# A change to a kernel

A Trainium2 kernel in raw Bass. Each change is traced through the code before it is run; then its result is given, and at the end why.

## The inputs

From the reference program:

~~~python
kernel_name = 'mk_hybrid_d1_jaxref_r4_7b71c8'
~~~

The reference program's inputs, by name, type and shape:

~~~text
L0_attn_a_x: float32 [8, 512, 256]
L0_attn_a_qkv_w: float32 [768, 256]
L0_attn_a_qkv_b: float32 [768]
L0_attn_a_out_w: float32 [256, 256]
L0_attn_a_out_b: float32 [256]
L0_attn_b_Wq: float32 [256, 256]
L0_attn_b_Wk: float32 [256, 256]
L0_attn_b_Wv: float32 [256, 256]
L0_attn_b_Wo: float32 [256, 256]
L0_ffn_Wq: float32 [256, 256]
L0_ffn_routers: float32 [255, 256]
L0_ffn_leaf_keys: float32 [256, 256]
L0_ffn_leaf_values: float32 [256, 256]
L0_ffn_Wout_w: float32 [256, 256]
L0_ffn_Wout_b: float32 [256]
~~~

## The kernel

This version passes the check below. Parts that the changes do not touch are left out, as marked.

~~~python
from contextlib import ExitStack
import numpy as np
import concourse.bass as bass
from concourse import mybir
F32 = mybir.dt.float32
BF16 = mybir.dt.bfloat16
ALU = mybir.AluOpType
ACT = mybir.ActivationFunctionType
AX_X = mybir.AxisListType.X
P = 128
BATCH, T, D = 8, 512, 256
HEADS = 16
DH = D // HEADS
PAIRS = DH // 2
TILES = T // P
KC = D // P
LEVELS = 8
LEAVES = 2 ** LEVELS
NODES = LEAVES - 1
EPS = 1e-5
THETA = 10000.0
SCALE = float(DH) ** -0.5
MASKED = -1e30
DMA = 16
GROUP = 4
GROUPS = HEADS // GROUP
COLS = 32
VALUE = DH + 1
QUERY_PARTS = (0, 0, 0, 1, 1, 2)
KEY_PARTS = (0, 1, 2, 0, 1, 0)
SPLITS = len(QUERY_PARTS)
SPLIT_ROWS = SPLITS * DH
SHIFT_ROW = SPLIT_ROWS
STACK_ROWS = SPLIT_ROWS + 1
STEPS = GROUPS * TILES
SLOTS = STEPS * GROUP
GROUP_SLOTS = SLOTS // GROUPS
LEAD = 24
SHIFT_LAG = 2
MIX_LAG = 8
OUT_LAG = MIX_LAG + 1
TURN_LAG = MIX_LAG + 4
RING = 4
SCORE_BANKS = 3
PHASES = 2 * BATCH
AHEAD = 3
FINISH = (
    ("bias_input", 0, (), 1), ("bias_input", 1, (), 3),
    ("turn_attended", 0, (18,), 19), ("turn_attended", 1, (19,), 20),
    ("project_out", 0, (21, 22), 23), ("project_out", 1, (23, 24), 25),
    ("moments", 0, (), 24), ("moments", 1, (), 26), ("spread", 0, (), 27),
    ("normalize", 0, (), 29), ("normalize", 1, (), 30),
    ("turn_normed", 0, (31,), 32), ("turn_normed", 1, (32,), 33),
    ("gates", 0, (34, 35), 36), ("gates", 1, (36, 37), 38),
    ("leaves", 0, (), 40), ("leaves", 1, (), 42), ("leaves", 2, (), 44), ("leaves", 3, (), 46), ("leaves", 4, (), 48),
    ("turn_leaves", 0, (50,), 51), ("turn_leaves", 1, (51,), 52),
    ("mix", 0, (53, 54), 55), ("mix", 1, (55, 56), 57),
)
PREPARE_PLAIN = (
    ("moments", 0, (), 0), ("moments", 1, (), 1), ("spread", 0, (), 2), ("normalize", 0, (), 4), ("normalize", 1, (), 5),
    ("turn_normed", 0, (6,), 7), ("turn_normed", 1, (7,), 8),
    ("heads_k", 0, (9, 10), 11), ("heads_k", 1, (11, 12), 13),
    ("heads_q", 0, (13, 14), 15), ("heads_q", 1, (15, 16), 17),
    ("high_k", 0, (), 11), ("rest_k", 0, (), 12), ("middle_k", 0, (), 13), ("low_k", 0, (), 14),
    ("high_k", 1, (), 13), ("rest_k", 1, (), 14), ("middle_k", 1, (), 15), ("low_k", 1, (), 16),
    ("high_q", 0, (), 15), ("rest_q", 0, (), 16), ("middle_q", 0, (), 17), ("low_q", 0, (), 18),
    ("high_q", 1, (), 17), ("rest_q", 1, (), 18), ("middle_q", 1, (), 19), ("low_q", 1, (), 20),
    ("values", 0, (SLOTS + 2, SLOTS + 3), SLOTS + 4), ("values", 1, (SLOTS + 4, SLOTS + 5), SLOTS + 6),
)
PREPARE_CAUSAL = (
    ("moments", 0, (), 0), ("moments", 1, (), 1), ("spread", 0, (), 2), ("normalize", 0, (), 4), ("normalize", 1, (), 5),
    ("turn_normed", 0, (6,), 7), ("turn_normed", 1, (7,), 8),
    ("heads_k", 0, (9, 10), 11), ("heads_k", 1, (11, 12), 13),
    ("products_k", 0, (), 12), ("products_k", 1, (), 12), ("products_k", 2, (), 14), ("products_k", 3, (), 14),
    ("heads_q", 0, (13, 14), 15), ("heads_q", 1, (15, 16), 17),
    ("rotate_k", 0, (), 17), ("rotate_k", 1, (), 17), ("high_k", 0, (), 18), ("high_k", 1, (), 18),
    ("products_q", 0, (), 18), ("products_q", 1, (), 18), ("products_q", 2, (), 19), ("products_q", 3, (), 19),
    ("rest_k", 0, (), 19), ("rest_k", 1, (), 20), ("middle_k", 0, (), 20), ("middle_k", 1, (), 21),
    ("low_k", 0, (), 21), ("low_k", 1, (), 22),
    ("rotate_q", 0, (), 24), ("rotate_q", 1, (), 24), ("high_q", 0, (), 25), ("high_q", 1, (), 25),
    ("rest_q", 0, (), 26), ("rest_q", 1, (), 27), ("middle_q", 0, (), 27), ("middle_q", 1, (), 28),
    ("low_q", 0, (), 28), ("low_q", 1, (), 29),
    ("values", 0, (SLOTS + 2, SLOTS + 3), SLOTS + 4), ("values", 1, (SLOTS + 4, SLOTS + 5), SLOTS + 6),
)
PREPARE_FIRST = (
    ("moments", 0), ("spread", 0), ("normalize", 0), ("moments", 1), ("spread", 1), ("normalize", 1),
# ... lines 87 to 91 left out
FINISH_LAST = (
# ... lines 93 to 99 left out
LEAF_LEVELS = ((0, 1, 2, 3), (4, 5), (6,), (7,), (7,))
BANK_STEPS = ("turn_attended", "project_out", "turn_normed", "gates", "turn_leaves", "mix", "heads_k", "heads_q",
              "values")
PLAIN_DMAS, CAUSAL_DMAS = 2 * SPLITS, 4 * SPLITS
EVENTS = (
    "scores_full", "max_done", "shift_full", "shift_row", "shift_sent0", "shift_sent1", "keyed_full",
    "exp_done", "causal_done", "mixed_done", "out_ready", "out_turned", "inverse_done", "attended",
    "moments_done", "spread_done", "variance", "rstd", "normed", "turned_full", "turned", "added_full",
    "x_ready", "biased", "gates_full", "gates", "level_done", "heads_full", "raw_ready", "product_done",
# ... lines 109 to 111 left out
def causal(n):
    return n >= PHASES - AHEAD or (n >= AHEAD and n % 2 == AHEAD % 2)
def element(n):
    if n >= PHASES - AHEAD:
        return n - PHASES + BATCH
    return n if n < AHEAD else (n - AHEAD) // 2 + (0 if causal(n) else AHEAD)
def alone(n):
    return n < 0 or n >= PHASES
def tiles(i, n):
    return range(2 * i, 2 * i + 2) if alone(n) else range(TILES)
def work_of(n):
    if n > 0:
        yield from ((m_slots, slot, step, i, n - 1) for step, i, m_slots, slot in FINISH)
    for m in (n, n + 1):
        if 0 < m < PHASES:
            for step, i, m_slots, slot in PREPARE_CAUSAL if causal(m) else PREPARE_PLAIN:
                if slot // SLOTS == n + 1 - m:
                    yield tuple(s % SLOTS for s in m_slots), slot % SLOTS, step, i, m
def schedule(n):
    due = {}
    for _, slot, step, i, m in sorted(work_of(n), key=lambda w: w[1]):
        due.setdefault(slot, []).append((step, i, m))
    return due
def matmul_schedule(n):
    due = {}
    for slots, _, step, i, m in sorted(work_of(n), key=lambda w: w[1]):
        for part, slot in enumerate(slots):
            due.setdefault(slot, []).append((step, i, m, part))
    return due
def score_unit(n, slot):
    n, unit = n + (slot + LEAD) // SLOTS, (slot + LEAD) % SLOTS
    return n, unit, unit // 16, unit % 16 // TILES, unit % TILES
def score_bank(n, unit):
    return (unit + n % 2) % SCORE_BANKS
def units_since(n, unit):
    before = [(p, u) for p in (n - 1, n) for u in range(SLOTS) if (p, u) < (n, unit)]
    return next(i for i, (p, u) in enumerate(reversed(before)) if score_bank(p, u) == score_bank(n, unit))
def shift_due(n, unit):
    return unit % 16 == SHIFT_LAG and 16 < n * SLOTS + unit < PHASES * SLOTS + 16
def out_due(n, slot):
    if slot % GROUP_SLOTS == (GROUP_SLOTS - GROUP + TURN_LAG) % GROUP_SLOTS and (n > 0 or slot >= TURN_LAG):
        return (slot // GROUP_SLOTS - (1 if TURN_LAG >= GROUP else 0)) % GROUPS
    return None
def work_banks():
    uses = [(step, i, 0, -1) for step, i in PREPARE_FIRST if step in BANK_STEPS]
    for n in range(PHASES + 1):
        for slot in range(-LEAD if n == 0 else 0, SLOTS if n < PHASES else 0):
            if shift_due(*score_unit(n, slot)[:2]):
                uses.append(("turn_max", n, slot))
            if slot >= 0:
                if out_due(n, slot) is not None:
                    uses.append(("turn_out", n, slot))
# ... lines 164 to 168 left out
    def __init__(self):
        self.n = dict.fromkeys(EVENTS, 0)
        self.last_read = {}
    def add(self, event, times=1):
        self.n[event] += times
    def some(self, event, back=0):
        return self.n[event] > back
    def of(self, event, back=0):
        return self.n[event] - back
    def next(self, event):
        self.add(event)
        return self.of(event)
def build(nc, x, w, out):
    with ExitStack() as ctx:
        def sb(name, shape, dt=F32):
            return ctx.enter_context(nc.sbuf_tensor(name, shape, dt))
        def bank(name, shape):
            return ctx.enter_context(nc.psum_tensor(name, shape, F32))
        def sem(name):
            return ctx.enter_context(nc.semaphore(name))
# ... lines 189 to 193 left out
        cosine = sb("cosine", [P, T])
        sine = sb("sine", [P, T])
        ident = sb("ident", [P, P])
        ident_b = sb("ident_b", [P, P], BF16)
        mask_b = sb("mask_b", [P, T], BF16)
        minus_half = sb("minus_half", [P, TILES])
        x_in = sb("x_in", [P, TILES, D])
# ... lines 201 to 205 left out
        q_stack = [sb(f"q_stack{s}", [P, HEADS, T], BF16) for s in range(2)]
        k_stack = [sb(f"k_stack{s}", [P, HEADS, T], BF16) for s in range(2)]
        v_flat = [sb(f"v_ones{s}", [P, TILES * HEADS * VALUE + COLS - VALUE]) for s in range(2)]
        def values_of(s):
            return v_flat[s][:, 0:TILES * HEADS * VALUE].rearrange("p (t h d) -> p t h d", t=TILES, h=HEADS)
# ... lines 211 to 214 left out
        scratch = sb("scratch", [P, 5, 1024])
        probs = [sb(f"probs{i}", [P, GROUP, T]) for i in range(RING)]
        out_raw = [sb(f"out_raw{i}", [P, T]) for i in range(2)]
        neg_max = [sb(f"neg_max{i}", [P, TILES, GROUP], BF16) for i in range(2)]
        shift_both = sb("shift_rows", [COLS + GROUP, T], BF16)
        shift_rows = [shift_both[COLS * i:COLS * i + GROUP, :] for i in range(2)]
        inverse = sb("inverse", [P, TILES, GROUP])
        moments = sb("moments", [P, TILES, 6])
        spread = sb("spread", [P, TILES, 2])
        variance = sb("variance", [P, TILES])
        rstd = sb("rstd", [P, TILES])
        def tiles_of(i):
            return scratch[:, i, :].rearrange("p (t n) -> p t n", t=TILES)
        def halves_of(i):
            return scratch[:, i, :].rearrange("p (c n) -> p c n", c=2)
        def staged(i, n):
            room = (x_kept, x_causal)[i // 2][:, 2 * (i % 2):2 * (i % 2) + 2, :].rearrange("p t n -> p (t n)")
            return room[:, 0:KC * n].rearrange("p (k n) -> p k n", k=KC)
# ... lines 233 to 236 left out
        def rest_of(which, m):
            return halves_of(1) if which == "q" and not causal(m) else halves_of(4)
        ps_max = [bank(f"ps_max{i}", [P, T]) for i in range(SCORE_BANKS)]
# ... lines 240 to 242 left out
        bank_of = {use: ps_work[i] for use, i in work_banks().items()}
        def by_tile(bank):
            return bank[:, :].rearrange("p (t n) -> p t n", t=2)
        def by_head(bank):
            return bank[:, :].rearrange("p (q j c) -> p q j c", q=TILES, j=GROUP)
        def as_rows(bank):
            return bank[0:GROUP, 0:T // 2].bitcast(BF16)
        on = {name: sem(name) for name in EVENTS}
        first_loaded = sem("first_loaded")
        fold_loaded = sem("fold_loaded")
        rest_loaded = sem("rest_loaded")
        zeroed = sem("zeroed")
        constants = sem("constants")
        rounded = sem("rounded")
        ones_made = sem("ones_made")
        ones_set = sem("ones_set")
        fold_full = sem("fold_full")
        leaf_sum = sem("leaf_sum")
        folded = sem("folded")
        FIRST = ("a_k", "a_q", "a_v", "a_k_bias", "a_q_bias", "a_v_bias")
        FOLD = ("ffn_q", "routers", "leaf_values", "ffn_o", "ffn_bias")
        REST = ("a_o", "b_q", "b_k", "b_v", "b_o", "a_o_bias", "cosine", "sine")
# ... lines 265 to 281 left out
        def program(core, steps, opening, closing):
            def phase(n):
                due = schedule(n)
                for slot in range(SLOTS):
                    core(n, slot)
                    for step, i, m in due.get(slot, ()):
                        if step in steps:
                            steps[step](m, i, n, bank_of.get((step, i, m, n)))
            for step, i in PREPARE_FIRST:
                if step in steps:
                    steps[step](0, i, -1, bank_of.get((step, i, 0, -1)))
            opening()
            for n in range(PHASES):
                phase(n)
            closing()
            for step, i in FINISH_LAST:
                if step in steps:
                    steps[step](PHASES - 1, i, PHASES, bank_of.get((step, i, PHASES - 1, PHASES)))
# ... lines 300 to 303 left out
        def kept(m):
            return x_kept if m < PHASES - 2 else x_moved if m < PHASES - 1 else x_plain
        @block.sync
        def _(sp):
            count = Count()
            def one(tensor, e):
                return tensor[e].rearrange("(t p) d -> p t d", p=P)
# ... lines 311 to 317 left out
                    sp.wait_ge(on["x_ready"], count.of("x_ready"))
                    sp.nop(nofuse=True)
                sp.dma_start(x_again[:, :, :], one(x, element(m))).then_inc(on["x_again"], DMA)
            def core(n, slot):
                if slot == 0:
                    if n > 0:
                        count.add("keyed_full", SLOTS)
                    else:
                        load_x(1)
                if slot == 10 and n + 2 < PHASES and not causal(n + 2):
                    load_x(n + 2)
                if slot == 40 and not causal(n):
                    load_again(n)
# ... lines 331 to 340 left out
            def stack_high(which):
                def step(m, i, n, bank):
                    count.add("high")
                    if i == 0:
                        return
                    if count.some("keyed_full"):
                        sp.wait_ge(on["keyed_full"], count.of("keyed_full"))
                        sp.nop(nofuse=True)
                    sp.wait_ge(on["high"], count.of("high"))
                    sp.nop(nofuse=True)
                    stack(m, which, 0)
                return step
            def stack_middle(which):
                def step(m, i, n, bank):
                    count.add("middle")
                    if i == 1:
                        sp.wait_ge(on["middle"], count.of("middle"))
                        sp.nop(nofuse=True)
                        stack(m, which, 1)
                return step
            def stack_low(which):
                def step(m, i, n, bank):
                    count.add("low")
                    if i == 1:
                        sp.wait_ge(on["low"], count.of("low"))
                        sp.nop(nofuse=True)
                        stack(m, which, 2)
                return step
            def normalize(m, i, n, bank):
                count.add("normed")
# ... lines 371 to 403 left out
                                 x_causal[:, some[0]:some[-1] + 1, :]).then_inc(on["stored"], DMA)
                    count.add("stored")
            def opening():
                pass
            sp.sem_inc(on["stored"], DMA)
            count.add("stored")
            load_x(0)
# ... lines 411 to 416 left out
            program(core, dict(high_k=stack_high("k"), middle_k=stack_middle("k"),
                                          low_k=stack_low("k"), high_q=stack_high("q"),
                                          middle_q=stack_middle("q"), low_q=stack_low("q"),
                                          normalize=normalize, project_out=project_out, mix=mix),
                    opening, opening)
            sp.wait_ge(on["stored"], count.of("stored") * DMA)
        @block.gpsimd
        def _(pool):
            count = Count()
            for t in (ident, mask_b):
                pool.memset(t[:, :], 0.0).then_inc(zeroed, 1)
            pool.memset(minus_half[:, :], -0.5).then_inc(zeroed, 1)
            for s in range(2):
                pool.memset(v_flat[s][:, TILES * HEADS * VALUE:], 0.0).then_inc(zeroed, 1)
                pool.memset(values_of(s)[:, :, :, DH:VALUE], 1.0).then_inc(constants, 1)
            pool.wait_ge(zeroed, 5)
            pool.affine_select(out=ident[:, :], in_=ident[:, :], compare_op=ALU.not_equal, fill=1.0, base=0,
# ... lines 434 to 438 left out
            pool.wait_ge(ones_made, 1)
            for s in range(2):
                pool.dma_start(k_stack[s][SHIFT_ROW:STACK_ROWS, :, :], ones).then_inc(ones_set, DMA)
            def send_shift(n, slot):
                n, unit, g, _, _ = score_unit(n, slot)
                if not shift_due(n, unit):
                    return
                n, g = (n, g - 1) if g else (n - 1, GROUPS - 1)
                pool.wait_ge(on["shift_row"], count.next("shift_row"))
                pool.nop(nofuse=True)
                sent = on["shift_sent0"] if g % 2 == 0 else on["shift_sent1"]
                pool.dma_start(q_stack[n % 2][SHIFT_ROW:STACK_ROWS, GROUP * g:GROUP * (g + 1), :],
                               shift_rows[g % 2]).then_inc(sent, DMA)
            def core(n, slot):
                send_shift(n, slot)
                step, r = slot // 4, slot % 4
                if r == 3:
                    count.add("exp_done", GROUP)
                    if causal(n):
                        kb = step % TILES
                        tile = probs[step % RING][:, :, P * kb:P * kb + P]
                        pool.wait_ge(on["exp_done"], count.of("exp_done"))
                        pool.nop(nofuse=True)
                        pool.affine_select(out=tile, in_=tile, compare_op=ALU.is_ge, fill=0.0, base=0,
                                           pattern=[[0, GROUP], [1, P]], channel_multiplier=-1)\
                            .then_inc(on["causal_done"], 1)
# ... lines 465 to 480 left out
            def normalize(m, i, n, bank):
                count.add("normed")
# ... lines 483 to 497 left out
            def heads(m, i, n, bank):
                if not causal(m):
                    count.add("raw_ready")
            def rotate(m, i, n, bank):
                if causal(m):
                    count.add("rotated")
# ... lines 504 to 511 left out
                return step
            def opening():
                pool.wait_ge(rest_loaded, DMA * len(REST))
                for slot in range(-LEAD, 0):
                    send_shift(0, slot)
            def closing():
                pass
            program(core, dict(bias_input=bias_input, spread=spread_step, normalize=normalize,
# ... lines 520 to 523 left out
        @block.scalar
        def _(act):
            count = Count()
            act.wait_ge(constants, 4)
            act.activation(ident_b[:, :], ident[:, :], ACT.Copy).then_inc(rounded, 1)
            act.wait_ge(first_loaded, DMA * len(FIRST))
            def core(n, slot):
                step, j = slot // GROUP, slot % GROUP
                kb = step % TILES
                q0 = P * kb if causal(n) else 0
                if j == 0:
                    if count.some("mixed_done", RING - 1):
                        act.wait_ge(on["mixed_done"], count.of("mixed_done", RING - 1))
                    count.add("mixed_done")
                act.wait_ge(on["keyed_full"], count.next("keyed_full"))
                act.activation(probs[step % RING][:, j, q0:T], ps_key[slot % 2][:, 0:T - q0], ACT.Exp,
                               scale=SCALE).then_inc(on["exp_done"], 1)
                ended = (GROUP_SLOTS - GROUP + OUT_LAG) % GROUP_SLOTS
                if slot % GROUP_SLOTS == ended and (n > 0 or slot >= GROUP_SLOTS):
                    copy_out((slot // GROUP_SLOTS - 1) % GROUPS, OUT_LAG // GROUP)
            def copy_out(g, begun):
                act.wait_ge(on["mixed_done"], count.of("mixed_done", begun))
                act.activation(out_raw[g % 2][:, :], ps_out[:, :], ACT.Copy).then_inc(on["out_ready"], 1)
            def opening():
                pass
            def closing():
                copy_out(GROUPS - 1, 0)
# ... lines 551 to 596 left out
        def _(dve):
            count = Count()
            def largest(n, slot):
                at = n, slot
                n, unit, g, j, qt = score_unit(n, slot)
                if n < PHASES:
                    keys = P * (qt + 1) if causal(n) else T
                    dve.wait_ge(on["scores_full"], count.next("scores_full"))
                    src, dst = ps_max[score_bank(n, unit)][:, 0:keys], neg_max[g % 2][:, qt, j:j + 1]
                    if causal(n):
                        dve.tensor_tensor_reduce(out=src, in0=src, in1=mask_b[:, T - keys:], scale=-1.0,
                                                 scalar=-MASKED, op0=ALU.add, op1=ALU.min, accum_out=dst)\
                           .then_inc(on["max_done"], 1)
                    else:
                        dve.tensor_reduce(out=dst, in_=src, axis=AX_X, op=ALU.max, negate=True)\
                           .then_inc(on["max_done"], 1)
                if shift_due(n, unit):
                    h, bank = (g + 1) % 2, bank_of["turn_max", *at]
                    sent = on["shift_sent0"] if h == 0 else on["shift_sent1"]
                    dve.wait_ge(on["shift_full"], count.next("shift_full"))
                    if count.some(f"shift_sent{h}"):
                        dve.wait_ge(sent, count.of(f"shift_sent{h}") * DMA)
                    count.add(f"shift_sent{h}")
                    dve.tensor_copy(shift_rows[h], as_rows(bank)).then_inc(on["shift_row"], 1)
            def divide(g, bank):
                turned = by_head(bank)
                if count.some("attended"):
                    dve.wait_ge(on["attended"], count.of("attended"))
                count.add("attended")
                dve.wait_ge(on["out_turned"], count.next("out_turned"))
                dve.reciprocal(inverse[:, :, :], turned[:, :, :, DH]).then_inc(on["inverse_done"], 1)
                dve.wait_ge(on["inverse_done"], count.next("inverse_done"))
                dst = attended[:, :, GROUP * DH * g:GROUP * DH * (g + 1)].rearrange("p q (j d) -> p q j d", j=GROUP)
                dve.tensor_tensor(dst, turned[:, :, :, 0:DH],
                                  inverse[:, :, :].unsqueeze(3).broadcast_to([P, TILES, GROUP, DH]), ALU.mult)\
                   .then_inc(on["attended"], 1)
            def core(n, slot):
                largest(n, slot)
                if out_due(n, slot) is not None:
                    divide(out_due(n, slot), bank_of["turn_out", n, slot])
            def opening():
                dve.wait_ge(fold_loaded, DMA * len(FOLD))
                dve.wait_ge(fold_full, 1)
                for c in range(KC):
                    dve.tensor_copy(gate_w[:, c, 0:NODES], ps_max[c][:, 0:NODES]).then_inc(folded, 1)
                    dve.tensor_tensor(leaf_w[:, c, :], ps_key[c][:, 0:D], attended[:, 0, :], ALU.add)\
                       .then_inc(leaf_sum, 1)
                dve.wait_ge(leaf_sum, KC)
                dve.tensor_scalar(leaf_w[:, :, :], leaf_w[:, :, :], 2.0 ** -LEVELS, None, ALU.mult).then_inc(folded, 1)
                for slot in range(-LEAD, 0):
                    largest(0, slot)
            def closing():
                divide(GROUPS - 1, bank_of["turn_out", PHASES, 0])
            def add(m, i, bank, src):
                two = slice(2 * i, 2 * i + 2)
                dst = x_causal if causal(m) else x_plain
                dve.wait_ge(on["added_full"], count.next("added_full"))
                dve.tensor_tensor(dst[:, two, :], by_tile(bank), src[:, two, :], ALU.add).then_inc(on["x_ready"], 1)
                count.add("x_ready")
# ... lines 656 to 757 left out
            def low_step(m, i, n, bank):
                count.add("low")
# ... lines 760 to 776 left out
        def _(pe):
            count = Count()
            def take(bank, event):
                if bank.name in count.last_read:
                    read, n = count.last_read[bank.name]
                    pe.wait_ge(on[read], count.of(read, count.n[read] - n))
                count.add(event)
                count.last_read[bank.name] = event, count.n[event]
            pe.wait_ge(constants, 4)
            pe.wait_ge(rounded, 1)
            pe.wait_ge(first_loaded, DMA * len(FIRST))
            def scores(n, unit, g, j, qt):
                if unit == 0:
                    held = on["stacked0"] if n % 2 == 0 else on["stacked1"]
                    count.add(f"stacked{n % 2}", CAUSAL_DMAS if causal(n) else PLAIN_DMAS)
                    pe.wait_ge(held, count.of(f"stacked{n % 2}") * DMA)
                h = GROUP * g + j
                keys = P * (qt + 1) if causal(n) else T
                back = units_since(n, unit)
                if count.some("max_done", back):
                    pe.wait_ge(on["max_done"], count.of("max_done", back))
                count.add("max_done")
                dst = ps_max[score_bank(n, unit)]
                pe.matmul(dst[:, 0:keys], q_stack[n % 2][0:SPLIT_ROWS, h, P * qt:P * qt + P],
                          k_stack[n % 2][0:SPLIT_ROWS, h, 0:keys], start=True, stop=True).then_inc(on["scores_full"], 1)
            def turn_max(g, begun, bank):
                pe.wait_ge(on["max_done"], count.of("max_done", begun))
                take(bank, "shift_row")
                for qt in range(TILES):
                    last = pe.transpose(as_rows(bank)[:, P * qt:P * qt + P], neg_max[g % 2][:, qt, :], ident_b[:, :])
                last.then_inc(on["shift_full"], 1)
            def ahead(n, slot):
                at = n, slot
                n, unit, g, j, qt = score_unit(n, slot)
                if n < PHASES:
                    scores(n, unit, g, j, qt)
                if shift_due(n, unit):
                    turn_max((g - 1) % GROUPS, SHIFT_LAG + 1 if n < PHASES else 0, bank_of["turn_max", *at])
            def by_key(n, slot):
                step, j = slot // GROUP, slot % GROUP
                g, kb = step // TILES, step % TILES
                q0 = P * kb if causal(n) else 0
                if kb == 0 and j == 0:
                    sent = on["shift_sent0"] if g % 2 == 0 else on["shift_sent1"]
                    pe.wait_ge(sent, count.next(f"shift_sent{g % 2}") * DMA)
                if count.some("exp_done", 1):
                    pe.wait_ge(on["exp_done"], count.of("exp_done", 1))
                count.add("exp_done")
                h = GROUP * g + j
                pe.matmul(ps_key[slot % 2][:, 0:T - q0], k_stack[n % 2][0:STACK_ROWS, h, P * kb:P * kb + P],
                          q_stack[n % 2][0:STACK_ROWS, h, q0:T], start=True, stop=True).then_inc(on["keyed_full"], 1)
            def mixed(n, step, begun):
                g, kb = step // TILES, step % TILES
                q0 = P * kb if causal(n) else 0
                if causal(n):
                    pe.wait_ge(on["causal_done"], count.next("causal_done"))
                else:
                    pe.wait_ge(on["exp_done"], count.of("exp_done", begun))
                if step == 0:
                    pe.wait_ge(on["values_ready"], count.of("values_ready"))
                if kb == 0:
                    if count.some("out_ready"):
                        pe.wait_ge(on["out_ready"], count.of("out_ready"))
                    count.add("out_ready")
                for j in range(GROUP):
                    at = VALUE * (HEADS * kb + GROUP * g + j)
                    last = pe.matmul(ps_out[COLS * j:COLS * j + COLS, q0:T], v_flat[n % 2][:, at:at + COLS],
                                     probs[step % RING][:, j, q0:T], start=(kb == 0), stop=(kb == TILES - 1),
                                     tile_position=(0, COLS * j))
                last.then_inc(on["mixed_done"], 1)
            def turn_out(g, bank):
                pe.wait_ge(on["out_ready"], count.of("out_ready"))
                take(bank, "attended")
                for qt in range(TILES):
                    last = pe.transpose(bank[:, P * qt:P * qt + P], out_raw[g % 2][:, P * qt:P * qt + P], ident[:, :])
                last.then_inc(on["out_turned"], 1)
            def core(n, slot):
                ahead(n, slot)
                if out_due(n, slot) is not None:
                    turn_out(out_due(n, slot), bank_of["turn_out", n, slot])
                by_key(n, slot)
                if slot % GROUP == MIX_LAG % GROUP:
                    step = (slot - MIX_LAG) // GROUP
                    if step >= 0:
                        mixed(n, step, MIX_LAG - GROUP + 1)
                    elif n > 0:
                        mixed(n - 1, step + STEPS, MIX_LAG - GROUP + 1)
            def opening():
                pe.wait_ge(fold_loaded, DMA * len(FOLD))
                for c in range(KC):
                    for k in range(KC):
                        pe.matmul(ps_max[c][:, 0:NODES], staged(0, D)[:, k, P * c:P * c + P], staged(1, NODES)[:, k, :],
                                  start=(k == 0), stop=(k == KC - 1))
                for c in range(KC):
                    for k in range(KC):
                        last = pe.matmul(ps_key[c][:, 0:D], staged(2, D)[:, k, P * c:P * c + P], staged(3, D)[:, k, :],
                                         start=(k == 0), stop=(k == KC - 1))
                last.then_inc(fold_full, 1)
                pe.wait_ge(folded, KC + 1)
                pe.wait_ge(ones_set, 2 * DMA)
                for slot in range(-LEAD, 0):
                    ahead(0, slot)
            def closing():
                for late in range(MIX_LAG // GROUP):
                    step = STEPS - MIX_LAG // GROUP + late
                    mixed(PHASES - 1, step, SLOTS - GROUP * (step + 1))
                turn_out(GROUPS - 1, bank_of["turn_out", PHASES, 0])
            def turn_tiles(src, i, bank):
                take(bank, "turned")
                for k in range(KC):
                    for t in range(2):
                        last = pe.transpose(by_tile(bank)[:, k, P * t:P * t + P], src[:, 2 * i + t, P * k:P * k + P],
                                            ident[:, :])
                last.then_inc(on["turned_full"], 1)
            def turn_attended(m, i, n, bank, parts):
                pe.wait_ge(on["attended"], count.of("attended"))
                turn_tiles(attended, i, bank)
            def turn_normed(m, i, n, bank, parts):
                pe.wait_ge(on["normed"], count.next("normed"))
                turn_tiles(normed_heads if n < m else normed_block, i, bank)
# ... lines 897 to 912 left out
            def project_out(m, i, n, bank, parts):
                rows(turned_block, weights["b_o" if causal(m) else "a_o"], i, bank, D, "x_ready", parts, "added_full")
            def gates(m, i, n, bank, parts):
                rows(turned_block, gate_w, i, bank, NODES, "gates", parts, "gates_full")
            def mix(m, i, n, bank, parts):
                rows(turned_block, leaf_w, i, bank, D, "x_ready", parts, "added_full")
            def values(m, i, n, bank, parts):
                rows(turned_heads, weights["b_v" if causal(m) else "a_v"], i, bank, D, "values_ready", parts, "values_full")
# ... lines 921 to 950 left out
def by_pairs(weight):
    inner = weight.shape[1:]
    return np.moveaxis(weight.reshape((HEADS, PAIRS, 2) + inner), (0, 1, 2), (2, 1, 0)).reshape((D,) + inner)
def by_dims(weight):
    inner = weight.shape[1:]
    return np.moveaxis(weight.reshape((HEADS // 2, 2, DH) + inner), (0, 1, 2), (2, 0, 1)).reshape((D,) + inner)
def rope_tables():
    rates = np.float32(THETA) ** (-(np.float32(2.0) * np.arange(PAIRS, dtype=np.float32)) / np.float32(DH))
    angles = np.repeat(rates.astype(np.float32), HEADS)[:, None] * np.arange(T, dtype=np.float32)[None, :]
    return np.cos(angles).astype(np.float32), np.sin(angles).astype(np.float32)
def kernel(**inputs):
# ... lines 962 to 977 left out
    w = {n[3:]: nc.dram_tensor(n, v.shape, F32, kind="ExternalInput").ap() for n, v in arrays.items()}
    out = nc.dram_tensor("out", (BATCH, T, D), F32, kind="ExternalOutput").ap()
# ... lines 980 to 982 left out
~~~

## The check

Each version is built for the chip and then run in the instruction-level simulator with its race detector on. The run must end, and the outputs must be finite and agree with the reference within bounds. A version can fail by a data race, a semaphore race, a deadlock, NaN or inf, wrong values, a read of memory that it has not written, or a refusal by the build. The simulator fills memory that was never written with NaN and refuses most reads of bytes that still belong to an earlier tile. The race detector takes semaphore waits and drains, with what follows from them, as order. Queue order serves between TensorE's matmuls and transposes, except in the row-tile case below; on another engine it does not order a compute instruction's write after an earlier compute instruction's read, whatever the distance. It also counts as data races, when nothing orders them, two engines on one PSUM bank and 32-partition quadrant, reads included; two matmuls from different row tiles of one tiling mode into one bank and quadrant; and two Pool instructions in which different Q7 cores both read or both write the same 16 partitions, the cores being counted from each operand's start partition. A wait on an engine's compute instruction covers its earlier compute instructions. Most reads of SBUF or PSUM bytes last written under another tensor's name are refused, padding included.

## Change 1, to the kernel above

~~~diff
--- before.py
+++ after.py
@@ -25,6 +25,7 @@
 GROUP = 4
 GROUPS = HEADS // GROUP
 COLS = 32
+BLOCKS = P // COLS
 VALUE = DH + 1
 QUERY_PARTS = (0, 0, 0, 1, 1, 2)
 KEY_PARTS = (0, 1, 2, 0, 1, 0)
@@ -39,48 +40,44 @@
 SHIFT_LAG = 2
 MIX_LAG = 8
 OUT_LAG = MIX_LAG + 1
-TURN_LAG = MIX_LAG + 4
+TURN_LAG = MIX_LAG + 5
 RING = 4
 SCORE_BANKS = 3
 PHASES = 2 * BATCH
 AHEAD = 3
 FINISH = (
     ("bias_input", 0, (), 1), ("bias_input", 1, (), 3),
-    ("turn_attended", 0, (18,), 19), ("turn_attended", 1, (19,), 20),
-    ("project_out", 0, (21, 22), 23), ("project_out", 1, (23, 24), 25),
-    ("moments", 0, (), 24), ("moments", 1, (), 26), ("spread", 0, (), 27),
-    ("normalize", 0, (), 29), ("normalize", 1, (), 30),
-    ("turn_normed", 0, (31,), 32), ("turn_normed", 1, (32,), 33),
-    ("gates", 0, (34, 35), 36), ("gates", 1, (36, 37), 38),
-    ("leaves", 0, (), 40), ("leaves", 1, (), 42), ("leaves", 2, (), 44), ("leaves", 3, (), 46), ("leaves", 4, (), 48),
-    ("turn_leaves", 0, (50,), 51), ("turn_leaves", 1, (51,), 52),
-    ("mix", 0, (53, 54), 55), ("mix", 1, (55, 56), 57),
+    ("turn_attended", 0, (13,), 14), ("turn_attended", 1, (14,), 15),
+    ("project_out", 0, (18, 19), 20), ("moments", 0, (), 21),
+    ("project_out", 1, (21, 22), 23), ("moments", 1, (), 23), ("spread", 0, (), 24),
+    ("normalize", 0, (), 27), ("normalize", 1, (), 28),
+    ("turn_normed", 0, (30,), 31), ("turn_normed", 1, (31,), 32),
+    ("gates", 0, (35, 37), 38), ("gates", 1, (38, 39), 40),
+    ("leaves", 0, (), 42), ("leaves", 1, (), 43), ("leaves", 2, (), 44), ("leaves", 3, (), 45), ("leaves", 4, (), 46),
+    ("turn_leaves", 0, (49,), 50), ("turn_leaves", 1, (53,), 54),
+    ("mix", 0, (58, 59), 60), ("mix", 1, (61, 62), 63),
 )
-PREPARE_PLAIN = (
-    ("moments", 0, (), 0), ("moments", 1, (), 1), ("spread", 0, (), 2), ("normalize", 0, (), 4), ("normalize", 1, (), 5),
-    ("turn_normed", 0, (6,), 7), ("turn_normed", 1, (7,), 8),
-    ("heads_k", 0, (9, 10), 11), ("heads_k", 1, (11, 12), 13),
-    ("heads_q", 0, (13, 14), 15), ("heads_q", 1, (15, 16), 17),
-    ("high_k", 0, (), 11), ("rest_k", 0, (), 12), ("middle_k", 0, (), 13), ("low_k", 0, (), 14),
-    ("high_k", 1, (), 13), ("rest_k", 1, (), 14), ("middle_k", 1, (), 15), ("low_k", 1, (), 16),
-    ("high_q", 0, (), 15), ("rest_q", 0, (), 16), ("middle_q", 0, (), 17), ("low_q", 0, (), 18),
-    ("high_q", 1, (), 17), ("rest_q", 1, (), 18), ("middle_q", 1, (), 19), ("low_q", 1, (), 20),
-    ("values", 0, (SLOTS + 2, SLOTS + 3), SLOTS + 4), ("values", 1, (SLOTS + 4, SLOTS + 5), SLOTS + 6),
+PREPARE = (
+    ("moments", 0, (), 37 - SLOTS), ("moments", 1, (), 38 - SLOTS), ("spread", 0, (), 39 - SLOTS),
+    ("normalize", 0, (), 47 - SLOTS), ("normalize", 1, (), 48 - SLOTS),
+    ("turn_normed", 0, (50 - SLOTS,), 51 - SLOTS), ("turn_normed", 1, (54 - SLOTS,), 55 - SLOTS),
+    ("heads_k", 0, (1, 2), 3), ("heads_k", 1, (3, 5), 6), ("heads_q", 0, (6, 7), 8), ("heads_q", 1, (10, 11), 12),
+    ("values", 0, (26, 27), 28), ("values", 1, (43, 45), 46),
 )
-PREPARE_CAUSAL = (
-    ("moments", 0, (), 0), ("moments", 1, (), 1), ("spread", 0, (), 2), ("normalize", 0, (), 4), ("normalize", 1, (), 5),
-    ("turn_normed", 0, (6,), 7), ("turn_normed", 1, (7,), 8),
-    ("heads_k", 0, (9, 10), 11), ("heads_k", 1, (11, 12), 13),
-    ("products_k", 0, (), 12), ("products_k", 1, (), 12), ("products_k", 2, (), 14), ("products_k", 3, (), 14),
-    ("heads_q", 0, (13, 14), 15), ("heads_q", 1, (15, 16), 17),
-    ("rotate_k", 0, (), 17), ("rotate_k", 1, (), 17), ("high_k", 0, (), 18), ("high_k", 1, (), 18),
-    ("products_q", 0, (), 18), ("products_q", 1, (), 18), ("products_q", 2, (), 19), ("products_q", 3, (), 19),
-    ("rest_k", 0, (), 19), ("rest_k", 1, (), 20), ("middle_k", 0, (), 20), ("middle_k", 1, (), 21),
-    ("low_k", 0, (), 21), ("low_k", 1, (), 22),
-    ("rotate_q", 0, (), 24), ("rotate_q", 1, (), 24), ("high_q", 0, (), 25), ("high_q", 1, (), 25),
-    ("rest_q", 0, (), 26), ("rest_q", 1, (), 27), ("middle_q", 0, (), 27), ("middle_q", 1, (), 28),
-    ("low_q", 0, (), 28), ("low_q", 1, (), 29),
-    ("values", 0, (SLOTS + 2, SLOTS + 3), SLOTS + 4), ("values", 1, (SLOTS + 4, SLOTS + 5), SLOTS + 6),
+PREPARE_PLAIN = PREPARE + (
+    ("high_k", 0, (), 3), ("rest_k", 0, (), 4), ("middle_k", 0, (), 5), ("low_k", 0, (), 6),
+    ("high_k", 1, (), 6), ("rest_k", 1, (), 7), ("middle_k", 1, (), 8), ("low_k", 1, (), 9),
+    ("high_q", 0, (), 8), ("rest_q", 0, (), 10), ("middle_q", 0, (), 11), ("low_q", 0, (), 12),
+    ("high_q", 1, (), 12), ("rest_q", 1, (), 13), ("middle_q", 1, (), 14), ("low_q", 1, (), 15),
+)
+PREPARE_CAUSAL = PREPARE + (
+    ("products_k", 0, (), 4), ("products_k", 1, (), 4), ("products_k", 2, (), 7), ("products_k", 3, (), 7),
+    ("rotate_k", 0, (), 10), ("rotate_k", 1, (), 11), ("high_k", 0, (), 11), ("high_k", 1, (), 12),
+    ("products_q", 0, (), 12), ("products_q", 1, (), 12), ("products_q", 2, (), 14), ("products_q", 3, (), 14),
+    ("rest_k", 0, (), 12), ("rest_k", 1, (), 13), ("middle_k", 0, (), 13), ("middle_k", 1, (), 14),
+    ("low_k", 0, (), 16), ("low_k", 1, (), 16), ("rotate_q", 0, (), 18), ("rotate_q", 1, (), 19),
+    ("high_q", 0, (), 19), ("high_q", 1, (), 20), ("rest_q", 0, (), 20), ("rest_q", 1, (), 21),
+    ("middle_q", 0, (), 21), ("middle_q", 1, (), 22), ("low_q", 0, (), 22), ("low_q", 1, (), 23),
 )
 PREPARE_FIRST = (
     ("moments", 0), ("spread", 0), ("normalize", 0), ("moments", 1), ("spread", 1), ("normalize", 1),
@@ -102,7 +99,7 @@
               "values")
 PLAIN_DMAS, CAUSAL_DMAS = 2 * SPLITS, 4 * SPLITS
 EVENTS = (
-    "scores_full", "max_done", "shift_full", "shift_row", "shift_sent0", "shift_sent1", "keyed_full",
+    "scores_full", "max_done", "shift_row", "shift_sent0", "shift_sent1", "keyed_full",
     "exp_done", "causal_done", "mixed_done", "out_ready", "out_turned", "inverse_done", "attended",
     "moments_done", "spread_done", "variance", "rstd", "normed", "turned_full", "turned", "added_full",
     "x_ready", "biased", "gates_full", "gates", "level_done", "heads_full", "raw_ready", "product_done",
@@ -119,14 +116,17 @@
     return n < 0 or n >= PHASES
 def tiles(i, n):
     return range(2 * i, 2 * i + 2) if alone(n) else range(TILES)
+def ready_late(m):
+    return m in (1, AHEAD, PHASES - 1)
 def work_of(n):
     if n > 0:
-        yield from ((m_slots, slot, step, i, n - 1) for step, i, m_slots, slot in FINISH)
-    for m in (n, n + 1):
-        if 0 < m < PHASES:
-            for step, i, m_slots, slot in PREPARE_CAUSAL if causal(m) else PREPARE_PLAIN:
-                if slot // SLOTS == n + 1 - m:
-                    yield tuple(s % SLOTS for s in m_slots), slot % SLOTS, step, i, m
+        yield from ((slots, slot, step, i, n - 1) for step, i, slots, slot in FINISH)
+    for m in range(max(n + 1, 1), min(n + 3, PHASES)):
+        for step, i, slots, slot in PREPARE_CAUSAL if causal(m) else PREPARE_PLAIN:
+            slots, slot = [(max(at, 0) if ready_late(m) else at) + SLOTS * (m - 1 - n) for at in slots], \
+                (max(slot, 0) if ready_late(m) else slot) + SLOTS * (m - 1 - n)
+            if 0 <= slot < SLOTS:
+                yield slots, slot, step, i, m
 def schedule(n):
     due = {}
     for _, slot, step, i, m in sorted(work_of(n), key=lambda w: w[1]):
@@ -156,8 +156,6 @@
     uses = [(step, i, 0, -1) for step, i in PREPARE_FIRST if step in BANK_STEPS]
     for n in range(PHASES + 1):
         for slot in range(-LEAD if n == 0 else 0, SLOTS if n < PHASES else 0):
-            if shift_due(*score_unit(n, slot)[:2]):
-                uses.append(("turn_max", n, slot))
             if slot >= 0:
                 if out_due(n, slot) is not None:
                     uses.append(("turn_out", n, slot))
@@ -194,7 +192,6 @@
         cosine = sb("cosine", [P, T])
         sine = sb("sine", [P, T])
         ident = sb("ident", [P, P])
-        ident_b = sb("ident_b", [P, P], BF16)
         mask_b = sb("mask_b", [P, T], BF16)
         minus_half = sb("minus_half", [P, TILES])
         x_in = sb("x_in", [P, TILES, D])
@@ -215,9 +212,8 @@
         scratch = sb("scratch", [P, 5, 1024])
         probs = [sb(f"probs{i}", [P, GROUP, T]) for i in range(RING)]
         out_raw = [sb(f"out_raw{i}", [P, T]) for i in range(2)]
-        neg_max = [sb(f"neg_max{i}", [P, TILES, GROUP], BF16) for i in range(2)]
-        shift_both = sb("shift_rows", [COLS + GROUP, T], BF16)
-        shift_rows = [shift_both[COLS * i:COLS * i + GROUP, :] for i in range(2)]
+        neg_max = [sb(f"neg_max{i}", [P, COLS], BF16) for i in range(2)]
+        shift_rows = [sb(f"shift_rows{i}", [P, COLS], BF16) for i in range(2)]
         inverse = sb("inverse", [P, TILES, GROUP])
         moments = sb("moments", [P, TILES, 6])
         spread = sb("spread", [P, TILES, 2])
@@ -245,15 +241,12 @@
             return bank[:, :].rearrange("p (t n) -> p t n", t=2)
         def by_head(bank):
             return bank[:, :].rearrange("p (q j c) -> p q j c", q=TILES, j=GROUP)
-        def as_rows(bank):
-            return bank[0:GROUP, 0:T // 2].bitcast(BF16)
         on = {name: sem(name) for name in EVENTS}
         first_loaded = sem("first_loaded")
         fold_loaded = sem("fold_loaded")
         rest_loaded = sem("rest_loaded")
         zeroed = sem("zeroed")
         constants = sem("constants")
-        rounded = sem("rounded")
         ones_made = sem("ones_made")
         ones_set = sem("ones_set")
         fold_full = sem("fold_full")
@@ -318,7 +311,21 @@
                     sp.wait_ge(on["x_ready"], count.of("x_ready"))
                     sp.nop(nofuse=True)
                 sp.dma_start(x_again[:, :, :], one(x, element(m))).then_inc(on["x_again"], DMA)
+            def send_shift(n, slot):
+                n, unit, g, _, _ = score_unit(n, slot)
+                if not shift_due(n, unit):
+                    return
+                n, g = (n, g - 1) if g else (n - 1, GROUPS - 1)
+                sp.wait_ge(on["shift_row"], count.next("shift_row"))
+                sp.nop(nofuse=True)
+                sent = on["shift_sent0"] if g % 2 == 0 else on["shift_sent1"]
+                row = q_stack[n % 2][SHIFT_ROW:STACK_ROWS, GROUP * g:GROUP * (g + 1), :]
+                row = row.rearrange("o j (t b q) -> o (j t) b q", t=TILES, b=BLOCKS)
+                for b in range(BLOCKS):
+                    sp.dma_start(row[:, :, b, :], shift_rows[g % 2][COLS * b:COLS * b + GROUP * TILES, :])\
+                      .then_inc(sent, DMA)
             def core(n, slot):
+                send_shift(n, slot)
                 if slot == 0:
                     if n > 0:
                         count.add("keyed_full", SLOTS)
@@ -404,6 +411,9 @@
                                  x_causal[:, some[0]:some[-1] + 1, :]).then_inc(on["stored"], DMA)
                     count.add("stored")
             def opening():
+                for slot in range(-LEAD, 0):
+                    send_shift(0, slot)
+            def closing():
                 pass
             sp.sem_inc(on["stored"], DMA)
             count.add("stored")
@@ -418,7 +428,7 @@
                                           low_k=stack_low("k"), high_q=stack_high("q"),
                                           middle_q=stack_middle("q"), low_q=stack_low("q"),
                                           normalize=normalize, project_out=project_out, mix=mix),
-                    opening, opening)
+                    opening, closing)
             sp.wait_ge(on["stored"], count.of("stored") * DMA)
         @block.gpsimd
         def _(pool):
@@ -426,6 +436,8 @@
             for t in (ident, mask_b):
                 pool.memset(t[:, :], 0.0).then_inc(zeroed, 1)
             pool.memset(minus_half[:, :], -0.5).then_inc(zeroed, 1)
+            for t in neg_max:
+                pool.memset(t[:, :], 0.0).then_inc(constants, 1)
             for s in range(2):
                 pool.memset(v_flat[s][:, TILES * HEADS * VALUE:], 0.0).then_inc(zeroed, 1)
                 pool.memset(values_of(s)[:, :, :, DH:VALUE], 1.0).then_inc(constants, 1)
@@ -439,18 +451,7 @@
             pool.wait_ge(ones_made, 1)
             for s in range(2):
                 pool.dma_start(k_stack[s][SHIFT_ROW:STACK_ROWS, :, :], ones).then_inc(ones_set, DMA)
-            def send_shift(n, slot):
-                n, unit, g, _, _ = score_unit(n, slot)
-                if not shift_due(n, unit):
-                    return
-                n, g = (n, g - 1) if g else (n - 1, GROUPS - 1)
-                pool.wait_ge(on["shift_row"], count.next("shift_row"))
-                pool.nop(nofuse=True)
-                sent = on["shift_sent0"] if g % 2 == 0 else on["shift_sent1"]
-                pool.dma_start(q_stack[n % 2][SHIFT_ROW:STACK_ROWS, GROUP * g:GROUP * (g + 1), :],
-                               shift_rows[g % 2]).then_inc(sent, DMA)
             def core(n, slot):
-                send_shift(n, slot)
                 step, r = slot // 4, slot % 4
                 if r == 3:
                     count.add("exp_done", GROUP)
@@ -512,8 +513,6 @@
                 return step
             def opening():
                 pool.wait_ge(rest_loaded, DMA * len(REST))
-                for slot in range(-LEAD, 0):
-                    send_shift(0, slot)
             def closing():
                 pass
             program(core, dict(bias_input=bias_input, spread=spread_step, normalize=normalize,
@@ -524,8 +523,6 @@
         @block.scalar
         def _(act):
             count = Count()
-            act.wait_ge(constants, 4)
-            act.activation(ident_b[:, :], ident[:, :], ACT.Copy).then_inc(rounded, 1)
             act.wait_ge(first_loaded, DMA * len(FIRST))
             def core(n, slot):
                 step, j = slot // GROUP, slot % GROUP
@@ -597,12 +594,11 @@
         def _(dve):
             count = Count()
             def largest(n, slot):
-                at = n, slot
                 n, unit, g, j, qt = score_unit(n, slot)
                 if n < PHASES:
                     keys = P * (qt + 1) if causal(n) else T
                     dve.wait_ge(on["scores_full"], count.next("scores_full"))
-                    src, dst = ps_max[score_bank(n, unit)][:, 0:keys], neg_max[g % 2][:, qt, j:j + 1]
+                    src, dst = ps_max[score_bank(n, unit)][:, 0:keys], neg_max[g % 2][:, TILES * j + qt:TILES * j + qt + 1]
                     if causal(n):
                         dve.tensor_tensor_reduce(out=src, in0=src, in1=mask_b[:, T - keys:], scale=-1.0,
                                                  scalar=-MASKED, op0=ALU.add, op1=ALU.min, accum_out=dst)\
@@ -610,14 +606,15 @@
                     else:
                         dve.tensor_reduce(out=dst, in_=src, axis=AX_X, op=ALU.max, negate=True)\
                            .then_inc(on["max_done"], 1)
+                    count.add("max_done")
                 if shift_due(n, unit):
-                    h, bank = (g + 1) % 2, bank_of["turn_max", *at]
+                    h = (g + 1) % 2
                     sent = on["shift_sent0"] if h == 0 else on["shift_sent1"]
-                    dve.wait_ge(on["shift_full"], count.next("shift_full"))
+                    dve.wait_ge(on["max_done"], count.of("max_done", SHIFT_LAG + 1 if n < PHASES else 0))
                     if count.some(f"shift_sent{h}"):
                         dve.wait_ge(sent, count.of(f"shift_sent{h}") * DMA)
-                    count.add(f"shift_sent{h}")
-                    dve.tensor_copy(shift_rows[h], as_rows(bank)).then_inc(on["shift_row"], 1)
+                    count.add(f"shift_sent{h}", BLOCKS)
+                    dve.transpose(shift_rows[h][:, :], neg_max[h][:, :]).then_inc(on["shift_row"], 1)
             def divide(g, bank):
                 turned = by_head(bank)
                 if count.some("attended"):
@@ -635,6 +632,7 @@
                 if out_due(n, slot) is not None:
                     divide(out_due(n, slot), bank_of["turn_out", n, slot])
             def opening():
+                dve.wait_ge(constants, 6)
                 dve.wait_ge(fold_loaded, DMA * len(FOLD))
                 dve.wait_ge(fold_full, 1)
                 for c in range(KC):
@@ -782,8 +780,7 @@
                     pe.wait_ge(on[read], count.of(read, count.n[read] - n))
                 count.add(event)
                 count.last_read[bank.name] = event, count.n[event]
-            pe.wait_ge(constants, 4)
-            pe.wait_ge(rounded, 1)
+            pe.wait_ge(constants, 6)
             pe.wait_ge(first_loaded, DMA * len(FIRST))
             def scores(n, unit, g, j, qt):
                 if unit == 0:
@@ -799,26 +796,18 @@
                 dst = ps_max[score_bank(n, unit)]
                 pe.matmul(dst[:, 0:keys], q_stack[n % 2][0:SPLIT_ROWS, h, P * qt:P * qt + P],
                           k_stack[n % 2][0:SPLIT_ROWS, h, 0:keys], start=True, stop=True).then_inc(on["scores_full"], 1)
-            def turn_max(g, begun, bank):
-                pe.wait_ge(on["max_done"], count.of("max_done", begun))
-                take(bank, "shift_row")
-                for qt in range(TILES):
-                    last = pe.transpose(as_rows(bank)[:, P * qt:P * qt + P], neg_max[g % 2][:, qt, :], ident_b[:, :])
-                last.then_inc(on["shift_full"], 1)
             def ahead(n, slot):
-                at = n, slot
                 n, unit, g, j, qt = score_unit(n, slot)
                 if n < PHASES:
                     scores(n, unit, g, j, qt)
-                if shift_due(n, unit):
-                    turn_max((g - 1) % GROUPS, SHIFT_LAG + 1 if n < PHASES else 0, bank_of["turn_max", *at])
             def by_key(n, slot):
                 step, j = slot // GROUP, slot % GROUP
                 g, kb = step // TILES, step % TILES
                 q0 = P * kb if causal(n) else 0
                 if kb == 0 and j == 0:
                     sent = on["shift_sent0"] if g % 2 == 0 else on["shift_sent1"]
-                    pe.wait_ge(sent, count.next(f"shift_sent{g % 2}") * DMA)
+                    count.add(f"shift_sent{g % 2}", BLOCKS)
+                    pe.wait_ge(sent, count.of(f"shift_sent{g % 2}") * DMA)
                 if count.some("exp_done", 1):
                     pe.wait_ge(on["exp_done"], count.of("exp_done", 1))
                 count.add("exp_done")
@@ -888,6 +877,7 @@
                         last = pe.transpose(by_tile(bank)[:, k, P * t:P * t + P], src[:, 2 * i + t, P * k:P * k + P],
                                             ident[:, :])
                 last.then_inc(on["turned_full"], 1)
+                return count.of("turned")
             def turn_attended(m, i, n, bank, parts):
                 pe.wait_ge(on["attended"], count.of("attended"))
                 turn_tiles(attended, i, bank)
~~~

### Trace

1. Hunks in order.
- Constants: `BLOCKS = 4`, `TURN_LAG` 12 to 13, new slots for `FINISH`, one shared `PREPARE` with negative slots.
- `EVENTS` loses `shift_full`.
- `ready_late` and a new `work_of` reach phase n+2. `work_banks` loses `turn_max`.
- Buffers: `ident_b` goes, `neg_max` becomes [128, 32] BF16, and `shift_rows` becomes two [128, 32] tensors. `as_rows` and `rounded` go.
- SP gains `send_shift` with four DMAs and its own opening. Pool loses its version and clears `neg_max`.
- ACT loses the identity copy.
- DVE writes column 4j+qt, waits on `max_done` and `constants`, and transposes.
- PE loses `turn_max`, waits for 6 constants, and waits for 4 DMAs per group. `turn_tiles` returns a count.

2. Does the transpose put the right numbers in the row? VectorE transposes 32x32 blocks, as the Trainium skill's VectorE page says. Thus `shift_rows[32b+r, q] = neg_max[32b+q, r]`, with r = 4j+qt. The destination is `"o j (t b q) -> o (j t) b q"`. The j step is 512 and the t step 128, with four t, so they merge at step 128. For b=2, r=6 (j=1, qt=2) the target is head j=1, column 256+64+q. The source row is 70, inside `COLS * b:COLS * b + 16`. This is query 64+q of tile 2, as required. The old DMA also paired a [1, ...] target with a source lacking that dim, and the element counts here are 512 on both sides. The target step stays inside one partition.

3. Are all bytes that the transpose reads written? Columns 0..15 come from `largest` and columns 16..31 from `pool.memset(t[:, :], 0.0)`. DVE waits `constants, 6` in its opening, before the first `largest`. The old total was 4 and two memsets are added, so 6 is every increment, in line with the old passing wait. The two operands are BF16 in SBUF with 128 partitions and 32 columns, both multiples of 32.

4. Is the read of `neg_max` after its writes? At unit 18, three maxima of the new group are already counted, and `count.of("max_done", 3)` gives 19-3 = 16, which is all of group 0. In a middle group at unit 34 it gives 32. At the end no unit of phase 16 is counted, so the back of 0 waits for all 1024.

5. Can a later maximum overwrite `neg_max` before the transpose has read it? Group 0 is transposed at unit 18, and unit 32 writes `neg_max[0]` again. VectorE queue order does not serve here. Before unit 32 DVE waits `scores_full`. The PE matmul behind it waited `max_done` of the bank's former use, about unit 29, and that DVE instruction comes after the transpose. A wait on it covers the transpose, so the chain holds.

6. `shift_rows` and its semaphores. Four DMAs add 64. DVE's second use of a parity waits 4*16 = 64 before rewriting, the third 128. No DMA of the next batch on that semaphore starts until the current 64 have all landed, because SP waits `shift_row`. PE waits 64, 128 and so on for the same parity. Full multiples only, and with the next batch held back in that way, DMAs that share a semaphore cannot satisfy the wait early with work of a later batch.

7. Is the shift row in `q_stack` still being read? The target was last read by `by_key` two phases before. `shift_row` follows `scores_full` of a later PE matmul, and that covers the earlier reads. The part stacks write rows 0..95, apart from row 96.

8. Can SP's new wait close a cycle? Sends fall at slots 10, 26, 42 and 58, plus slot -6 in the opening. DVE's transpose at slot 10 needs PE scores to slot 10, and SP work from earlier slots. The scores of the next phase's unit 0 stand at slot 40 and need stacks whose last steps are at slot 23. The `x_again` load at 40 waits for `project_out` at 20 and 23. The printed lines show no backward need.

9. `TURN_LAG` 13: (16-4+13)%16 = 9. The last mix of a group is at slot 4 of the next group, `copy_out` at 5, `turn_out` at 9. In phase 0, slot 9 is below 13 and is skipped; slot 25 gives group 0. In phase 1, slot 9 gives group 3, before `turn_attended` at 13. The next divide, at 25, waits `out_turned`, a PE instruction after both turns, so `attended` is safe.

10. `work_of`: for m=4, the moments at 37-64 appear in phase 2 at slot 37, and `turn_normed` has PE slot 50 and reader 51, both in the same phase. For m=1, 3 and 15, negative slots clamp to 0. The stable sort keeps moments, spread, normalize, turn in that order. Plain phase 0 mixes at phase 1 slot 63, so m=3 must wait for phase 2, as it does. Element 7 is plain phase 12 and mixes in phase 13, so m=15 is prepared in phase 14. Element 1 ends in phase 2, with m=5 beginning in phase 3 at slot 37. Element 6 ends in phase 11, with m=14 beginning in phase 12.

11. Do work banks stall PE before a reader due later? PE first slot to reader: 1-3, 3-6, 6-8, 9-9, 10-12, 13-14, 14-15, 18-20, 21-23, 25, 26-28, 30-31, 31-32, 35-38, 38-40, 41, 43-46, 49-50, 50-51, 53-54, 54-55, 57, 58-60, 61-63. If the two uses before are on the other bank and the same bank in turn, the same-bank reader always ends before the new start, for example 46 before 50. The assignment in `work_banks` is partly left out.

12. Early preparation against buffers. `turned_heads` for m+1 is rewritten at 51 and 55, after values' last PE part at 45, and the copy follows a later PE transpose. `v_flat[m%2]` is written at 28 and 46 of phase m-1; mixes of phase m-2 end at slot 4, before the values matmuls. `mixed` at slot 8 counts only values already scheduled. `load_x(n+2)` at slot 10 precedes its moments at 37. The stacks wait `keyed_full` of 64n, enough for the buffer of phase n-1.

13. Scratch order. Causal rotate_k still follows products_k and precedes products_q; `rest_q` at 20 follows `low_k` at 16. `products_q` 2 and 3 now come after `rest_k` 0. The waits inside products, rest_part and leaves are left out. So are keep and move, which must have `x_moved` filled before phase 12 slot 37. No printed line contradicts them.

14. Removed waits: ACT's `constants` wait went with its only printed need, `ident_b`. PE reads `ident` under `constants, 6`. The `turn_tiles` return value is unused and harmless.

15. Weighing: no printed line gives a fault. The riskiest new access is the reuse of `neg_max` after the DVE transpose, closed by `scores_full` through PE's `max_done` wait. The residual risk is the unseen keep and move timing for the earlier preparation. The forecast is a pass.

Verdict before the run: it passes the check (chance of passing: 71 in 100).

### Result

The version deadlocked.

~~~text
DeadlockException: Deadlock detected!
simulate(): machine quiescent with 11 timeline(s) still parked — deadlock:
  Core 0: ACT waits for PE, PE waits for ACT.
  Core 0: ACT is stuck at I-2148 (Activation, kernel.py:536): keyed_full (Sem105) is 25 and must be >= 26. PE I-9499 (Matmult, kernel.py:815) would add 1, but comes 5 instructions after I-9493, where PE is stuck; 998 more instructions would add to it.
  Core 0: PE is stuck at I-9493 (EventSemaphore, just before kernel.py:840): out_ready (Sem109) is 1 and must be >= 2. ACT I-2177 (Activation, kernel.py:543) would add 1, but comes 16 instructions after I-2148, where ACT is stuck; 62 more instructions would add to it.
  Core 0: DVE is stuck at I-5379 (Reciprocal, kernel.py:624): out_turned (Sem110) is 0 and must be >= 1. PE I-9497 (Matmult, kernel.py:840) would add 1, but comes 4 instructions after I-9493, where PE is stuck; 63 more instructions would add to it.
  Core 0: PL is stuck at I-1199 (EventSemaphore, just before kernel.py:480): variance (Sem115) is 3 a
~~~

## Trying a fix

PE waits for `out_ready` 2 while it is 1; ACT needs `keyed_full` 26, which comes from PE's later `by_key` at slot 25. PE adds to its `out_ready` count in `mixed` when `kb == 0`: group 0 at slot 8, group 1 at slot 24. ACT copies group 0 at slot 21 and group 1 only at slot 37. With lag 12, `turn_out` ran at slot 24 before that slot's `mixed`, so the count was 1. `TURN_LAG = MIX_LAG + 5` moves it to slot 25, after the second add. It then demands the copy of group 1. DVE's `out_turned` wait follows from this; Pool's line is cut. The repair must subtract the one group already begun, as `mixed` and `copy_out` do with `begun`; the closing call has none and passes 0. This keeps the new lag.

~~~diff
--- before.py
+++ after.py
@@ -834,6 +834,6 @@
                                      tile_position=(0, COLS * j))
                 last.then_inc(on["mixed_done"], 1)
-            def turn_out(g, bank):
-                pe.wait_ge(on["out_ready"], count.of("out_ready"))
+            def turn_out(g, bank, begun):
+                pe.wait_ge(on["out_ready"], count.of("out_ready", begun))
                 take(bank, "attended")
                 for qt in range(TILES):
@@ -843,5 +843,5 @@
                 ahead(n, slot)
                 if out_due(n, slot) is not None:
-                    turn_out(out_due(n, slot), bank_of["turn_out", n, slot])
+                    turn_out(out_due(n, slot), bank_of["turn_out", n, slot], 1)
                 by_key(n, slot)
                 if slot % GROUP == MIX_LAG % GROUP:
@@ -870,5 +870,5 @@
                     step = STEPS - MIX_LAG // GROUP + late
                     mixed(PHASES - 1, step, SLOTS - GROUP * (step + 1))
-                turn_out(GROUPS - 1, bank_of["turn_out", PHASES, 0])
+                turn_out(GROUPS - 1, bank_of["turn_out", PHASES, 0], 0)
             def turn_tiles(src, i, bank):
                 take(bank, "turned")
~~~

At slot 25 the wait becomes 1, the copy of group 0; at slot 9 of phase 1 it becomes 4, the copy of group 3. The closing call still waits for all 64. `out_raw` is safe: ACT rewrites a half only after a `mixed_done` of PE work behind the earlier turn. The stop came in phase 0, so later phases and causal steps, with their left-out waits on scratch and kept inputs, have not been exercised. A second fault there is the main risk. Chance of passing: 66 in 100.

The patched version passed the check.

The pass confirms that PE's target was one copy too high. The patch cures the fault: each turn still waits for the copy of its own group, and neither the new slots nor any overlap is given up. The literal 1 holds at this lag; with `TURN_LAG` back at 12, slot 24 would wait for 0, so it has to follow the constant. The patched version was not run on a chip.

## Why change 1 failed

A wait on a running count has to cover the copy that the instruction reads, whatever the engine has counted since, and may ask for a later copy only if the producer of that copy does not need work behind the wait. The rule comes from the code's counts, and the runs bear it out. Before the change, the order in PE's `core` protected the turn: `turn_out` stands before `mixed` in the same slot. A chip would hang too: the hang page of the Trainium skill lists unsatisfiable semaphore waits as a cause.

The trace in hindsight. Step 9 went wrong by omission. It rightly set "The last mix of a group is at slot 4 of the next group, `copy_out` at 5, `turn_out` at 9" and stopped at data order. It did not recount `count.of("out_ready")` at the new slot, and left out the mix at slot 8 of the same window.

The printed condition `if slot % GROUP == MIX_LAG % GROUP` with `if kb == 0` and `count.add("out_ready")` shows the count rising at slots 8, 24, 40 and 56, one slot before the turns at 9, 25, 41 and 57. Comparing the target at slot 25 with the slot of ACT's next copy would have shown the cycle.

Step 8 looked for a cycle through SP's new wait and step 11 for stalls at the work banks, so neither covered the wait on `out_ready`. Step 15 then said that no printed line gives a fault, which is false. The recounts in steps 4 and 5 (16, 32, 1024 and bank reuse by unit 29) hold.

To carry over. When a lag constant moves a consumer past another call in the same engine's program, recompute the value of every running count that its waits read, and check that the producer of that value does not depend on work that stands behind the waiting instruction.
